# A change to a kernel

A Trainium2 kernel in raw Bass. Each change is traced through the code before it is run; then its result is given, and at the end why.

## The inputs

From the reference program:

~~~python
kernel_name = 'mk_conv_seq_d4_conv_nhwc768_r4_a6371a'
~~~

The reference program's inputs, by name, type and shape:

~~~text
x: float32 [4, 16, 16, 192]
L0_conv_norm1_g: float32 [192]
L0_conv_norm1_b: float32 [192]
L0_conv_qkv_w: float32 [192, 576]
L0_conv_qkv_b: float32 [576]
L0_conv_proj_w: float32 [192, 192]
L0_conv_proj_b: float32 [192]
L0_conv_rel_pos_h: float32 [27, 16]
L0_conv_rel_pos_w: float32 [27, 16]
L0_conv_norm2_g: float32 [192]
L0_conv_norm2_b: float32 [192]
L0_conv_mlp_w1: float32 [192, 768]
L0_conv_mlp_b1: float32 [768]
L0_conv_mlp_w2: float32 [768, 192]
L0_conv_mlp_b2: float32 [192]
L1_conv_wq: float32 [192, 576]
L1_conv_bq: float32 [576]
L1_conv_wk: float32 [192, 576]
L1_conv_bk: float32 [576]
L1_conv_wv: float32 [192, 576]
L1_conv_bv: float32 [576]
L1_conv_rel_pos_0: float32 [31, 48]
L1_conv_rel_pos_1: float32 [31, 48]
L1_conv_wo: float32 [576, 192]
L1_conv_bo: float32 [192]
L1_conv_ln1_scale: float32 [192]
L1_conv_ln1_offset: float32 [192]
L1_conv_ln2_scale: float32 [192]
L1_conv_ln2_offset: float32 [192]
L1_conv_w1: float32 [192, 768]
L1_conv_b1: float32 [768]
L1_conv_w2: float32 [768, 192]
L1_conv_b2: float32 [192]
L2_conv_g1: float32 [192]
L2_conv_beta1: float32 [192]
L2_conv_w_qkv: float32 [192, 576]
L2_conv_b_qkv: float32 [576]
L2_conv_w_proj: float32 [192, 192]
L2_conv_b_proj: float32 [192]
L2_conv_rel_pos_h: float32 [27, 16]
L2_conv_rel_pos_w: float32 [27, 16]
L2_conv_g2: float32 [192]
L2_conv_beta2: float32 [192]
L2_conv_w_fc1: float32 [192, 768]
L2_conv_b_fc1: float32 [768]
L2_conv_w_fc2: float32 [768, 192]
L2_conv_b_fc2: float32 [192]
L3_conv_w1: float32 [2, 8, 24, 24]
L3_conv_b1: float32 [2, 8, 24]
L3_conv_w2: float32 [2, 8, 24, 24]
L3_conv_b2: float32 [2, 8, 24]
~~~

## The kernel

This version passes the check below. Parts that the changes do not touch are left out, as marked.

~~~python
from contextlib import ExitStack
import numpy as np
import concourse.bass as bass
from concourse import mybir
F32 = mybir.dt.float32
F32R = mybir.dt.float32r
ALU = mybir.AluOpType
ACT = mybir.ActivationFunctionType
AX = mybir.AxisListType
NB, IMG, C = 4, 16, 192
TOK = IMG * IMG
NT = NB * TOK
TILES = NT // 128
CK = C // 2
HEADS, HALF = 12, 6
FF = 4 * C
FM = FF // 128
BIG = 1e30
EDGE = 14
STRIP_A = NB * IMG * 2
STRIP_B = NB * 2 * EDGE
NE = STRIP_A + STRIP_B
FREQ = IMG // 2 + 1
MODES = IMG * FREQ
MT = MODES // 2
NBLK, BS = 8, C // 8
SHRINK = 0.01
class Layer:
    def __init__(self, index, head_dim, window, eps, gelu):
        self.index, self.hd, self.win, self.eps, self.gelu = index, head_dim, window, eps, gelu
        self.split = head_dim == 16
        self.pads = IMG % window != 0
        self.dim = HEADS * head_dim
        self.scale = head_dim ** -0.5
        self.per_chunk = CK // head_dim
        self.chunks = HEADS // self.per_chunk
        self.bufs = 1 if self.split else 2
        self.slot = 32 if head_dim == 16 else 64
        self.vcol = 32 if head_dim == 16 else 52
        self.per_group = 128 // self.slot
# ... lines 41 to 45 left out
        self.pc = self.npad // 2
# ... lines 47 to 50 left out
        self.rows = self.max_row + parts
        self.aug_dmas = 5 if self.split else 3
        self.units = 5 if self.pads else 4
LAYERS = [Layer(0, 16, 14, 1e-5, ACT.Gelu), Layer(1, 48, 16, 1e-5, ACT.Gelu_apprx_tanh),
          Layer(2, 16, 14, 1e-6, ACT.Gelu)]
def key_constants(L):
    w, parts = L.win, 2 if L.split else 1
    n = TOK + L.pad_cols
    hot = np.zeros((w, parts, 2, n), np.float32)
    masks = np.zeros((5 if L.pads else 0, n), np.float32)
    ones = np.ones((parts, n), np.float32)
    for kh in range(IMG):
        for kw in range(IMG):
            j = kh * IMG + kw
            hot[w - 1 - kh % w, :, 0, j] = 1
            hot[w - 1 - kw % w, :, 1, j] = 1
            if L.pads:
                masks[kh // w, j] = 1
                masks[2 + kw // w, j] = 1
    for p in range(L.npad):
        kh, kw = divmod(p, w)
        j = TOK + p
        hot[w - 1 - kh, :, 0, j] = 1
        hot[w - 1 - kw, :, 1, j] = 1
        real_h, real_w = kh < IMG - w, kw < IMG - w
        if real_h and real_w:
            masks[0, j] = masks[1, j] = 1
        elif real_h:
            masks[3, j] = 1
        elif real_w:
            masks[1, j] = 1
        else:
            masks[4, j] = 1
    return np.ascontiguousarray(np.concatenate([hot.reshape(-1, n), masks, ones]))
def query_masks():
    m = np.zeros((5, IMG, IMG), np.float32)
    low = np.arange(IMG) < EDGE
    m[0, ~low, :] = -BIG
    m[1, low, :] = -BIG
    m[2, :, ~low] = -BIG
    m[3, :, low] = -BIG
    m[4, :EDGE, :EDGE] = -BIG
    return m.reshape(5, TOK)
def fourier():
    pos = np.arange(IMG)
    h, w, kh, kw = np.meshgrid(pos, pos, pos, np.arange(FREQ), indexing="ij")
    ang = 2 * np.pi * ((h * kh + w * kw) % IMG) / IMG
    cos, sin = np.cos(ang).reshape(TOK, MODES) / IMG, np.sin(ang).reshape(TOK, MODES) / IMG
    weight = np.tile(np.where((np.arange(FREQ) == 0) | (np.arange(FREQ) == FREQ - 1), 1.0, 2.0), IMG)
    fwd = np.concatenate([cos, -sin], 1)
    inv = np.stack([(cos * weight).T, (-sin * weight).T])
    fwd = fwd.reshape(2, 128, 2 * MODES).transpose(1, 0, 2)
    inv = inv.reshape(2, 2, MT, TOK).transpose(2, 1, 0, 3)
    return np.ascontiguousarray(fwd, np.float32), np.ascontiguousarray(inv, np.float32)
class Count:
    def __init__(self, nc, ctx, name, per_layer, step=1):
        self.sem = ctx.enter_context(nc.semaphore(name))
        self.base = [sum(per_layer[:i]) for i in range(len(per_layer) + 1)]
        self.step = step
    def at(self, layer, i):
        return self.sem, self.step * (self.base[layer] + i + 1)
RING = 6
MAX_BANK, SCORE_BANK, TR_BANK, O_BANK = (0, 1), (2, 3, 4), 5, (6, 7)
def attention_steps(L):
    n = L.index
    out = []
    def chunk_units(c):
        return [(kind, c, u) for kind in ("q", "k", "rh", "rw") for u in range(2)]
    if n == 0:
        out += [("ln", 0, 0, 0), ("ln", 0, 1, 2)]
    out += [("v", t, 0, 4 + 2 * (t % 2)) for t in range(TILES)]
    upfront = 1 if L.split else 2
    bank = 0
    for c in range(upfront):
        for unit in chunk_units(c):
            out.append((*unit, bank))
            bank = (bank + 1) % 6
        out += [("aug", h, 0, 0) for h in range(c * L.per_chunk, (c + 1) * L.per_chunk)]
    out += [("max", 0, 0, 0), ("maxT", 0, 0, 0), ("max", 1, 0, 0)]
    first = {0: 1, 1: 0, 2: 1}[n]
    later = [unit for c in range(upfront, L.chunks) for unit in chunk_units(c)]
    per_head = 3 if L.split else 4
    pending, ready, scored = None, upfront * L.per_chunk, 0
    waiting = list(range(ready, HEADS))
    def lay_out_heads():
        while waiting and waiting[0] < ready and waiting[0] - RING < scored:
            out.append(("aug", waiting.pop(0), 0, 0))
    for h in range(HEADS):
        quota = [per_head if h >= first else 0]
        def unit():
            nonlocal ready
            if later and quota[0]:
                quota[0] -= 1
                u = later.pop(0)
                out.append((*u, TR_BANK))
                if u[0] == "rw" and u[2] == 1:
                    ready = (u[1] + 1) * L.per_chunk
                    lay_out_heads()
        if h + 1 < HEADS:
            out.append(("maxT", h + 1, 0, 0))
        unit()
        out.append(("scores", h, 0, 0))
        scored = h + 1
        lay_out_heads()
        if pending is not None:
            out += [("norm", pending, 0, 0), ("norm", pending, 1, 0)]
            pending = None
        unit()
        if h + 2 < HEADS:
            out.append(("max", h + 2, 0, 0))
        unit()
        if h % 2:
            out.append(("pv", h - 1, 0, 0))
            unit()
        if (h + 1) % L.per_group == 0:
            out.append(("copy_o", h // L.per_group, 0, 0))
            pending = h // L.per_group
        unit() if h % 2 == 0 else None
    assert not later
    out += [("norm", pending, 0, 0), ("norm", pending, 1, 0)]
    out += [("proj", t, 0, t % 4) for t in range(4)] + [("ln", 1, 0, 4)]
    out += [("proj", t, 0, t % 4) for t in range(4, TILES)] + [("ln", 1, 1, 6)]
    out += [("up", m, 0, m % 4) for m in range(FM)]
    out += [("down", t, 0, 4 + t % 4) for t in range(4)]
    out += [("up", m, 1, (m + 2) % 4) for m in range(FM)]
    if n + 1 < len(LAYERS):
        out.append(("next_ln", 0, 0, 0))
    out += [("down", t, 0, 4 + t % 4) for t in range(4, TILES)]
    if n + 1 < len(LAYERS):
        out.append(("next_ln", 0, 1, 2))
    return out
def all_steps():
    for L in LAYERS:
        for step, i, u, bank in attention_steps(L):
            if step == "next_ln":
                yield LAYERS[L.index + 1], "ln", i, u, bank
            else:
                yield L, step, i, u, bank
def build(nc, io, out):
    with ExitStack() as ctx:
        _build(nc, ctx, io, out)
def _build(nc, ctx, io, out):
    def sb(where, name, shape, dt=F32):
        return where.enter_context(nc.sbuf_tensor(name, shape, dt))
    def count(name, per_layer, step=1):
        return Count(nc, ctx, name, per_layer, step)
    X = sb(ctx, "X", [128, TILES, C])
    XN = sb(ctx, "XN", [128, TILES, C])
    XT = sb(ctx, "XT", [CK, 2, NT])
    IDN = sb(ctx, "IDN", [128, 128])
    SEL = {s: sb(ctx, f"SEL{s}", [128, 128]) for s in (32, 64)}
    STAT = sb(ctx, "STAT", [128, TILES, 6])
    MV = sb(ctx, "MV", [128, TILES, 2])
    STD = sb(ctx, "STD", [128, TILES])
    RSTD = sb(ctx, "RSTD", [128, TILES])
    EPS = sb(ctx, "EPS", [128, 2])
    WQKV = sb(ctx, "WQKV", [CK, 2, 3 * max(L.dim for L in LAYERS)])
    COL = [sb(ctx, f"COL{L.index}", [128, 8 + 2 * L.chunks + FM]) for L in LAYERS]
    SKB = [sb(ctx, f"SKB{L.index}", [CK, L.chunks]) for L in LAYERS]
    VB = [sb(ctx, f"VB{L.index}", [128, L.dim]) for L in LAYERS]
    B2 = [sb(ctx, f"B2_{L.index}", [128, C]) for L in LAYERS]
    RB = [sb(ctx, f"RB{L.index}", [CK, 2, L.rel, L.per_chunk]) for L in LAYERS]
    PS = ctx.enter_context(nc.psum_tensor("PS", [128, 8, 512], F32))
    mem = []
    for L in LAYERS:
# ... lines 216 to 223 left out
        rw = L.per_chunk * L.win
# ... lines 225 to 235 left out
            m["PP"] = sb(attn, f"PP{n}", [L.pc, 2, 2, NE])
# ... lines 237 to 245 left out
        m["PT"] = sb(attn, f"PT{n}", [128, 2, 2, NT])
# ... lines 247 to 254 left out
    spectral.enter_context(nc.sbuf_tensor("under_mlp", [128, 11000], F32))
    FW = sb(spectral, "FW", [128, 2, 2 * MODES])
    GI = sb(spectral, "GI", [MT, 2, 2, TOK])
    WS = sb(spectral, "WS", [CK, 2, 2, 2, CK])
# ... lines 259 to 262 left out
    XF = sb(spectral, "XF", [CK, 2, 2, NB * MODES])
    O1 = sb(spectral, "O1", [CK, 2, 2, NB * MODES])
    O2 = sb(spectral, "O2", [MT, 2, NB, 2, 2, CK])
    SH = sb(spectral, "SH", [MT, 2, 2, 2 * C])
    Y = sb(spectral, "Y", [128, TILES, C])
    spectral.close()
    def per(f):
        return [f(L) for L in LAYERS] + [0]
    dve_step = ctx.enter_context(nc.semaphore("dve_step"))
    x_in = count("x_in", [1, 0, 0, 0], 16)
    const_in = count("const_in", [4 + 4 * 3, 0, 0, 0], 16)
    wqkv_in = count("wqkv_in", [1, 1, 1, 0], 16)
    wp_in = count("wp_in", [1, 1, 1, 0], 16)
    mlp_in = count("mlp_in", [2, 2, 2, 0], 16)
# ... lines 277 to 282 left out
    pad_values = count("pad_values", per(lambda L: 1 if L.pads else 0))
    pad_keys = count("pad_keys", per(lambda L: L.chunks if L.pads else 0))
    skb_done = count("skb_done", [1, 1, 1, 0])
# ... lines 286 to 289 left out
    xt_done = count("xt_done", [8, 8, 8, 0])
    v_psum = count("v_psum", [TILES] * 3 + [0])
    v_done = count("v_done", [TILES] * 3 + [0])
    two = per(lambda L: 2 * L.chunks)
    two_split = per(lambda L: 2 * L.chunks if L.split else 0)
    psum_of = {kind: count(kind + "_psum", two) for kind in ("q", "k", "rh", "rw")}
# ... lines 296 to 298 left out
    split_hi, split_lo = count("split_hi", two_split), count("split_lo", two_split)
# ... lines 300 to 306 left out
                  for p in (0, 1)]
    scores_psum = count("scores_psum", per(lambda L: HEADS * L.units))
    probs_done = count("probs_done", per(lambda L: HEADS * L.units))
    pv_done = count("pv_done", [HEADS // 2] * 3 + [0])
    o_copied = count("o_copied", per(lambda L: 2 * L.groups))
    sums_psum = count("sums_psum", per(lambda L: 2 * L.groups))
    sums_inv = count("sums_inv", per(lambda L: 2 * L.groups))
# ... lines 314 to 330 left out
    def aug_at(L, h):
        return aug_in[h % RING].at(L.index, (h // RING + 1) * L.aug_dmas - 1)
    def max_row_at(L, h):
        k = 2 if L.split else 1
        return max_row_in[h % 2].at(L.index, (h // 2 + 1) * k - 1)
    def chunk_read(L, c):
        return [aug_at(L, h) for h in range(c * L.per_chunk, (c + 1) * L.per_chunk)]
    def values(L, t, h):
        return mem[L.index]["V"][:, t, h * L.vcol:h * L.vcol + L.slot]
    def image(ap):
        return ap.rearrange("r (b y x) -> r b y x", b=NB, y=IMG)
    def rel_views(L, m, step, c, u, bank, low):
        rows = L.per_chunk * L.win
        tile = m["REL"][c % L.bufs][:, 2 * low + (step == "rw"), :]
        part = slice(8 * u, 8 * u + 8)
        if step == "rh":
            return image(tile)[:, :, part, :], PS[0:rows, bank, :].rearrange("r (y b x) -> r b y x", b=NB, y=8)
        return image(tile)[:, :, :, part], PS[0:rows, bank, :].rearrange("r (x b y) -> r b y x", b=NB, x=8)
    def raw(ap):
        return ap.bitcast(F32) if ap.dtype == F32R else ap
    block = ctx.enter_context(nc.Block())
    @block.sync
    def _(sp):
        sp.dma_start(X[:, :, :], io["x"].rearrange("(t p) c -> p t c", p=128)).then_inc(x_in.sem, 16)
        for dst, src in ((IDN[:, :], io["idn"]), (EPS[:, :], io["eps"]), (SEL[32][:, :], io["sel32"]),
                         (SEL[64][:, :], io["sel64"])):
            sp.dma_start(dst, src).then_inc(const_in.sem, 16)
        for L in LAYERS:
            n = L.index
            for dst, src in ((COL[n][:, :], io[f"col{n}"]), (VB[n][:, :], io[f"vb{n}"].partition_broadcast(128)),
                             (B2[n][:, :], io[f"b2_{n}"].partition_broadcast(128)),
                             (RB[n][:, :, :, :], io[f"rb{n}"])):
                sp.dma_start(dst, src).then_inc(const_in.sem, 16)
        def load_wqkv(n):
            sp.dma_start(WQKV[:, :, 0:3 * LAYERS[n].dim], io[f"wqkv{n}"]).then_inc(wqkv_in.sem, 16)
        def load_attention(L):
            n, m = L.index, mem[L.index]
            rows = L.rows - L.rel_row
            if L.split:
                sp.dma_start(m["KC32"][:, :], io[f"kc{n}"]).then_inc(masks_in.sem, 16)
                sp.dma_start(m["QM32"][:, :], io["qm"]).then_inc(masks_in.sem, 16)
            if n:
                sp.wait_ge(*x_end.at(n - 1, TILES - 1))
            sp.dma_start(m["WP"][:, :, :], io[f"wp{n}"]).then_inc(wp_in.sem, 16)
            if L.split:
                sp.wait_ge(*masks_cast.at(n, 1))
            for s in range(RING):
                kdst = raw(m["KA"][L.rel_row:L.rows, s, :])
                ksrc = raw(m["KC"][:, :]) if L.split else io[f"kc{n}"]
                sp.dma_start(kdst[:, 0:NT].rearrange("r (b t) -> r b t", b=NB),
                             ksrc[:, 0:TOK].unsqueeze(1).broadcast_to([rows, NB, TOK])).then_inc(aug_const.sem, 16)
                if L.split:
                    sp.dma_start(kdst[:, NT:], ksrc[:, TOK:]).then_inc(aug_const.sem, 16)
                    sp.dma_start(raw(m["QA"][L.mask_row:L.max_row, s, :]).rearrange("r (b t) -> r b t", b=NB),
                                 raw(m["QM"][:, :]).unsqueeze(1).broadcast_to([5, NB, TOK]))\
                        .then_inc(aug_const.sem, 16)
        load_wqkv(0)
        load_attention(LAYERS[0])
        for L, step, h, u, bank in all_steps():
            n, m = L.index, mem[L.index]
            if step == "aug":
# ... lines 392 to 420 left out
                for r, part in enumerate((m["NRH"], m["NRL"]) if L.split else (m["NR"],)):
                    sp.dma_start(raw(m["QA"][L.max_row + r:L.max_row + r + 1, s, :]), raw(part[:, p, :]))\
                        .then_inc(max_row_in[p].sem, 16)
            elif step == "scores" and h == HEADS - 1:
                sp.wait_ge(*scores_psum.at(n, L.units * HEADS - 1))
                sp.dma_start(m["W1"][:, :, :], io[f"w1_{n}"]).then_inc(mlp_in.sem, 16)
                sp.dma_start(m["W2"][:, :, :], io[f"w2_{n}"]).then_inc(mlp_in.sem, 16)
                if n + 1 < len(LAYERS):
# ... lines 429 to 446 left out
    def _(pool):
        def prepare(L):
# ... lines 449 to 456 left out
                ins = nc.gpsimd.memset(v[:, t, :, L.hd:L.hd + 1], 1.0)
            ins.then_inc(v_ones.sem, 1)
            if L.pads:
                pool.wait_ge(*const_in.at(0, 15))
                nc.gpsimd.memset(m["BV"][:, :, L.hd + 1:], 0.0)
                nc.gpsimd.memset(m["BV"][:, :, L.hd:L.hd + 1], 1.0)
                nc.gpsimd.tensor_copy(m["BV"][:, :, 0:L.hd],
# ... lines 464 to 470 left out
        for L, step, i, u, bank in all_steps():
# ... lines 472 to 507 left out
                .then_inc(s2_clamped.sem, 1)
    @block.scalar
    def _(act):
        act.wait_ge(*const_in.at(0, 15))
        for L, step, i, u, bank in all_steps():
            n, m = L.index, mem[L.index]
            if step == "ln":
# ... lines 515 to 523 left out
                                         scale=g[:, k:k + 1], bias=g[:, 2 + k:3 + k]).then_inc(xt_done.sem, 1)
            elif step in ("q", "k"):
                if i >= L.bufs and u == 0:
                    for wait in chunk_read(L, i - L.bufs):
                        act.wait_ge(*wait)
                act.wait_ge(*psum_of[step].at(n, 2 * i + u))
                dst = m[step][i % L.bufs][:, u * 512:(u + 1) * 512]
                if step == "q":
# ... lines 532 to 538 left out
            elif step == "rh" or (step == "rw" and L.split):
# ... lines 540 to 544 left out
                nc.scalar.activation(dst, src, ACT.Copy)\
                    .then_inc((rh_hi_done if step == "rh" else rw_hi_done).sem if L.split else rh_done.sem, 1)
            elif step == "scores":
                h = i
                if h >= 2:
                    act.wait_ge(*pv_done.at(n, h // 2 - 1))
                for k in range(L.units):
                    j = L.units * h + k
                    act.wait_ge(*scores_psum.at(n, j))
                    if k < 4:
                        dst, src = m["PT"][:, h % 2, k % 2, (k // 2) * 512:(k // 2 + 1) * 512], \
                            PS[:, SCORE_BANK[j % 3], :]
                    else:
                        dst, src = m["PP"][:, h % 2, :, :], PS[0:L.pc, SCORE_BANK[j % 3], 0:2 * NE]
                    nc.scalar.activation(dst, src, ACT.Exp).then_inc(probs_done.sem, 1)
            elif step == "copy_o":
                act.wait_ge(*pv_done.at(n, (i + 1) * L.per_group // 2 - 1))
                if i:
                    act.wait_ge(*o_done.at(n, 2 * i - 1))
                for k in range(2):
                    nc.scalar.activation(m["OS"][:, k, :], PS[:, O_BANK[k], :], ACT.Copy).then_inc(o_copied.sem, 1)
# ... lines 566 to 584 left out
    def _(dve):
        steps = [0]
        def link(ins):
            steps[0] += 1
            ins.then_inc(dve_step, 1)
            dve.wait_ge(dve_step, steps[0])
        dve.wait_ge(*x_in.at(0, 0))
        for L, step, i, u, bank in all_steps():
            n, m = L.index, mem[L.index]
            if step == "ln":
                s, tiles = i, range(4 * u, 4 * u + 4)
# ... lines 596 to 614 left out
            elif step == "v":
                t = i
                if t == 0:
                    dve.wait_ge(*const_in.at(0, 15))
                    dve.wait_ge(*v_ones.at(n, 0))
                    nc.vector.tensor_scalar(SKB[n][:, :], COL[n][0:CK, 8 + L.chunks:8 + 2 * L.chunks], L.scale,
                                            None, ALU.mult).then_inc(skb_done.sem, 1)
                dve.wait_ge(*v_psum.at(n, t))
                nh = HEADS if L.hd == 16 else HEADS // 2
                v = m["V"][:, t, 0:HEADS * L.vcol].rearrange("p (h d) -> p h d", h=HEADS)
                for g in range(HEADS // nh):
                    ins = nc.vector.tensor_tensor(
                        v[:, g * nh:(g + 1) * nh, 0:L.hd],
                        PS[:, bank + g, 0:nh * L.hd].rearrange("p (h d) -> p h d", h=nh),
                        VB[n][:, g * nh * L.hd:(g + 1) * nh * L.hd].rearrange("p (h d) -> p h d", h=nh), ALU.add)
                ins.then_inc(v_done.sem, 1)
            elif step == "k" and u == 0 and L.pads:
                if i:
                    for wait in chunk_read(L, i - 1):
                        dve.wait_ge(*wait)
                nc.vector.tensor_scalar(m["k"][0][:, NT:],
                                        COL[n][0:CK, 8 + L.chunks + i:9 + L.chunks + i].broadcast_to([CK, L.pad_cols]),
                                        L.scale, None, ALU.mult).then_inc(pad_keys.sem, 1)
# ... lines 638 to 649 left out
                nc.vector.tensor_copy(dst, src).then_inc(rw_done.sem, 1)
            elif step == "max":
                h = i
                if h >= 2:
                    dve.wait_ge(*maxT_psum.at(n, h - 2))
                for k in range(TILES):
                    j = TILES * h + k
                    dve.wait_ge(*max_psum.at(n, j))
                    nc.vector.tensor_reduce(m["NM"][:, h % 2, k:k + 1], PS[:, MAX_BANK[j % 2], 0:TOK + L.npad],
# ... lines 659 to 691 left out
        def shrink(u):
            b, mt = divmod(u, 2)
            dve.wait_ge(*s2_clamped.at(3, u))
            view = "p (c r k) -> p r c k"
            nc.vector.tensor_tensor(O2[:, mt, b, :, :, :], SH[:, 0, u % 2, :].rearrange(view, c=2, r=2),
                                    SH[:, 1, u % 2, :].rearrange(view, c=2, r=2), ALU.subtract)\
                .then_inc(s2_done.sem, 1)
# ... lines 699 to 712 left out
    def _(pe):
        free_by = {}
        def claim(bank, event):
            if bank in free_by:
                pe.wait_ge(*free_by[bank])
            free_by[bank] = event
        def mm(dst, lhsT, rhs, start, stop, loose=False):
            return nc.tensor.matmul(dst, lhsT, rhs, start=start, stop=stop, skip_group_check=loose)
        pe.wait_ge(*const_in.at(0, 15))
        for L, step, i, u, bank in all_steps():
            n, m, D = L.index, mem[L.index], L.dim
            if step == "ln":
# ... lines 725 to 731 left out
                    last.then_inc(xt_psum.sem, 1)
            elif step == "v":
                t = i
                if t == 0:
                    pe.wait_ge(*wqkv_in.at(n, 0))
                pe.wait_ge(*xt_done.at(n, 2 * (t // 4) + 1))
                wide = min(D, 288)
                for g in range(D // wide):
# ... lines 740 to 743 left out
                last.then_inc(v_psum.sem, 1)
            elif step in ("q", "k"):
                c, part = i, int(step == "k")
                claim(bank, (k_done if part else q_done).at(n, 2 * c + u))
                for k in range(2):
                    last = mm(PS[0:CK, bank, :], WQKV[:, k, part * D + c * CK:part * D + (c + 1) * CK],
                              XT[:, k, u * 512:(u + 1) * 512], k == 0, k == 1)
                last.then_inc(psum_of[step].sem, 1)
            elif step in ("rh", "rw"):
                c, axis = i, int(step == "rw")
                claim(bank, (rw_done if axis else rh_done).at(n, 2 * c + u))
                pe.wait_ge(*q_done.at(n, 2 * c + 1))
                rows = L.per_chunk * L.win
                qd = image(m["q"][c % L.bufs][:, :])
# ... lines 758 to 763 left out
            elif step == "max":
                h, s = i, i % RING
                pe.wait_ge(*aug_at(L, h))
                pe.wait_ge(*aug_const.at(n, const_rows[n] - 1))
                for k in range(TILES):
                    j, b = TILES * h + k, k // 2
                    claim(MAX_BANK[j % 2], max_done.at(n, j))
                    keys, wide = m["KA"][0:L.max_row, s, b * TOK:(b + 1) * TOK], TOK
# ... lines 772 to 781 left out
                nc.tensor.transpose(PS[0:TILES, TR_BANK, 0:128], m["NM"][:, h % 2, :], IDN[:, :])\
                    .then_inc(maxT_psum.sem, 1)
            elif step == "scores":
                h, s = i, i % RING
                pe.wait_ge(*max_row_at(L, h))
                for k in range(4):
                    j = L.units * h + k
                    claim(SCORE_BANK[j % 3], probs_done.at(n, j))
                    for b in (2 * (k // 2), 2 * (k // 2) + 1):
                        k0 = b * TOK + (k % 2) * 128
                        last = mm(PS[:, SCORE_BANK[j % 3], (b % 2) * TOK:(b % 2 + 1) * TOK],
                                  m["KA"][:, s, k0:k0 + 128], m["QA"][:, s, b * TOK:(b + 1) * TOK], True, True)
                    last.then_inc(scores_psum.sem, 1)
                if L.pads:
                    j = L.units * h + 4
                    claim(SCORE_BANK[j % 3], probs_done.at(n, j))
                    q = image(m["QA"][:, s, :])
                    for pc in range(2):
                        keys = m["KA"][:, s, NT + pc * L.pc:NT + (pc + 1) * L.pc]
                        dst = PS[0:L.pc, SCORE_BANK[j % 3], pc * NE:(pc + 1) * NE]
                        mm(dst[:, 0:STRIP_A], keys, q[:, :, :, EDGE:], True, True)
                        last = mm(dst[:, STRIP_A:], keys, q[:, :, EDGE:, 0:EDGE], True, True)
                    last.then_inc(scores_psum.sem, 1)
            elif step == "pv":
                pair = (i, i + 1)
                if i % L.per_group == 0:
                    for k in range(2):
                        claim(O_BANK[k], o_copied.at(n, 2 * (i // L.per_group) + k))
                pe.wait_ge(*probs_done.at(n, L.units * (i + 2) - 1))
                if L.pads and i == 0:
                    pe.wait_ge(*pad_values.at(n, 0))
                o = {(h, k): PS[h % L.per_group * L.slot:(h % L.per_group + 1) * L.slot, O_BANK[k], :]
                     for h in pair for k in range(2)}
                for b in range(NB):
                    for kc in range(2):
                        for h in pair:
                            last = mm(o[h, b // 2][:, (b % 2) * TOK:(b % 2 + 1) * TOK], values(L, 2 * b + kc, h),
                                      m["PT"][:, h % 2, kc, b * TOK:(b + 1) * TOK],
                                      b % 2 == 0 and kc == 0, kc == 1, True)
                if L.pads:
                    na, nb = STRIP_A // 2, STRIP_B // 2
                    for k in range(2):
                        for pc in range(2):
# ... lines 825 to 871 left out
        for bank in range(8):
# ... lines 873 to 906 left out
def _pack(inputs):
    def f(name):
        return np.asarray(inputs[name])
    def cols(v, parts):
        return v.reshape(-1, parts).T
    def rows(w, parts):
        return w.reshape(-1, parts, w.shape[-1]).transpose(1, 0, 2)
# ... lines 914 to 917 left out
    for L, (prefix, keys) in zip(LAYERS, names):
        n = L.index
        g1, o1, g2, o2, rh, rw, wp, bp, w1, b1, w2, b2 = (f(prefix + k) for k in keys.split())
# ... lines 921 to 925 left out
        col = np.zeros((128, 8 + 2 * L.chunks + FM), np.float32)
        at = 0
# ... lines 928 to 934 left out
        rb = np.zeros((L.per_chunk, L.hd, 2, L.rel, L.per_chunk), np.float32)
# ... lines 936 to 944 left out
    for slot, row in ((32, 16), (64, 48)):
        sel = np.zeros((128, 128), np.float32)
# ... lines 947 to 949 left out
    arrays["eps"] = np.tile(np.array([1e-5, 1e-6], np.float32), (128, 1))
    arrays["fwd"], arrays["inv"] = fourier()
    per = CK // BS
# ... lines 953 to 961 left out
def kernel(**inputs):
    import concourse.bacc as _bacc
    from concourse.bass_utils import run_bass_kernel_spmd as _run
    nc = _bacc.Bacc("TRN2", target_bir_lowering=False, num_devices=1)
    arrays = _pack(inputs)
    io = {k: nc.dram_tensor(f"in_{k}", v.shape, F32, kind="ExternalInput").ap() for k, v in arrays.items()}
    out = nc.dram_tensor("out_y", (NT, C), F32, kind="ExternalOutput").ap()
    build(nc, io, out)
    r = _run(nc, [{f"in_{k}": v for k, v in arrays.items()}], core_ids=[0])
    return r.results[0]["out_y"].reshape(NB, IMG, IMG, C)
~~~

## The check

Each version is built for the chip and then run in the instruction-level simulator with its race detector on. The run must end, and the outputs must be finite and agree with the reference within bounds. A version can fail by a data race, a semaphore race, a deadlock, NaN or inf, wrong values, a read of memory that it has not written, or a refusal by the build. The simulator fills memory that was never written with NaN and refuses most reads of bytes that still belong to an earlier tile.

## Change 1, to the kernel above

~~~diff
--- before.py
+++ after.py
@@ -51,6 +51,7 @@
         self.rows = self.max_row + parts
         self.aug_dmas = 5 if self.split else 3
         self.units = 5 if self.pads else 4
+        self.per_pair = 2 if self.split else 8
 LAYERS = [Layer(0, 16, 14, 1e-5, ACT.Gelu), Layer(1, 48, 16, 1e-5, ACT.Gelu_apprx_tanh),
           Layer(2, 16, 14, 1e-6, ACT.Gelu)]
 def key_constants(L):
@@ -111,63 +112,75 @@
         return self.sem, self.step * (self.base[layer] + i + 1)
 RING = 6
 MAX_BANK, SCORE_BANK, TR_BANK, O_BANK = (0, 1), (2, 3, 4), 5, (6, 7)
+def alternate(main, extra):
+    taken = 0
+    for i, step in enumerate(main):
+        yield step, False
+        while taken * len(main) < (i + 1) * len(extra):
+            yield extra[taken], True
+            taken += 1
+def spread(main, extra):
+    return [step for step, _ in alternate(main, extra)] if main else extra
 def attention_steps(L):
     n = L.index
     out = []
     def chunk_units(c):
         return [(kind, c, u) for kind in ("q", "k", "rh", "rw") for u in range(2)]
     if n == 0:
-        out += [("ln", 0, 0, 0), ("ln", 0, 1, 2)]
-    out += [("v", t, 0, 4 + 2 * (t % 2)) for t in range(TILES)]
+        out.append(("ln", 0, 0, 0))
     upfront = 1 if L.split else 2
+    early = [("q", 0, 0), ("k", 0, 0)]
+    out += [(*unit, 4 + k) for k, unit in enumerate(early)]
+    out.append(("ln", 0, 1, 2))
     bank = 0
     for c in range(upfront):
         for unit in chunk_units(c):
-            out.append((*unit, bank))
-            bank = (bank + 1) % 6
+            if unit not in early:
+                out.append((*unit, bank))
+                bank = (bank + 1) % 4
         out += [("aug", h, 0, 0) for h in range(c * L.per_chunk, (c + 1) * L.per_chunk)]
-    out += [("max", 0, 0, 0), ("maxT", 0, 0, 0), ("max", 1, 0, 0)]
-    first = {0: 1, 1: 0, 2: 1}[n]
-    later = [unit for c in range(upfront, L.chunks) for unit in chunk_units(c)]
-    per_head = 3 if L.split else 4
-    pending, ready, scored = None, upfront * L.per_chunk, 0
-    waiting = list(range(ready, HEADS))
+    out += [("v", t, 0, 4 + 2 * (t % 2)) for t in range(TILES)]
+    units = [unit for c in range(upfront, L.chunks) for unit in chunk_units(c)]
+    if L.split:
+        out += [(*units.pop(0), k) for k in range(4)]
+    for h in range(2):
+        out += [("max", h, k, 0) for k in range(4)] + [("maxT", h, 0, 0)]
+    waiting = list(range(upfront * L.per_chunk, HEADS))
+    ready, scored = upfront * L.per_chunk, 0
     def lay_out_heads():
         while waiting and waiting[0] < ready and waiting[0] - RING < scored:
             out.append(("aug", waiting.pop(0), 0, 0))
-    for h in range(HEADS):
-        quota = [per_head if h >= first else 0]
-        def unit():
-            nonlocal ready
-            if later and quota[0]:
-                quota[0] -= 1
-                u = later.pop(0)
-                out.append((*u, TR_BANK))
-                if u[0] == "rw" and u[2] == 1:
-                    ready = (u[1] + 1) * L.per_chunk
+    finished = []
+    for h in range(0, HEADS, 2):
+        main = [("scores", a, k, 0) for a in (h, h + 1) for k in range(L.units)]
+        main += [("pv", h, k, 0) for k in range(L.units if L.pads else NB)]
+        maxima = []
+        if h + 2 < HEADS:
+            for a in (h + 2, h + 3):
+                maxima += [("max", a, k, 0) for k in range(4)] + [("maxT", a, 0, 0)]
+        mine, units = units[:L.per_pair], units[L.per_pair:]
+        extra = [(*unit, TR_BANK) for unit in mine]
+        for k, norm in enumerate(finished):
+            extra.insert(min(1 + 3 * k, len(extra)), norm)
+        finished = []
+        fill = spread(maxima, extra)
+        for step, filled in alternate(main, fill):
+            if not filled:
+                out.append(step)
+                if step[0] == "scores" and step[2] == L.units - 1:
+                    scored = step[1] + 1
                     lay_out_heads()
-        if h + 1 < HEADS:
-            out.append(("maxT", h + 1, 0, 0))
-        unit()
-        out.append(("scores", h, 0, 0))
-        scored = h + 1
-        lay_out_heads()
-        if pending is not None:
-            out += [("norm", pending, 0, 0), ("norm", pending, 1, 0)]
-            pending = None
-        unit()
-        if h + 2 < HEADS:
-            out.append(("max", h + 2, 0, 0))
-        unit()
-        if h % 2:
-            out.append(("pv", h - 1, 0, 0))
-            unit()
-        if (h + 1) % L.per_group == 0:
-            out.append(("copy_o", h // L.per_group, 0, 0))
-            pending = h // L.per_group
-        unit() if h % 2 == 0 else None
-    assert not later
-    out += [("norm", pending, 0, 0), ("norm", pending, 1, 0)]
+            else:
+                out.append(step)
+                if step[0] == "rw" and step[2] == 1:
+                    ready = (step[1] + 1) * L.per_chunk
+                    lay_out_heads()
+        if (h + 2) % L.per_group == 0:
+            g = h // L.per_group
+            out.append(("copy_o", g, 0, 0))
+            finished = [("norm", g, 0, 0), ("norm", g, 1, 0)]
+    out += finished
+    assert not units and not waiting
     out += [("proj", t, 0, t % 4) for t in range(4)] + [("ln", 1, 0, 4)]
     out += [("proj", t, 0, t % 4) for t in range(4, TILES)] + [("ln", 1, 1, 6)]
     out += [("up", m, 0, m % 4) for m in range(FM)]
@@ -176,8 +189,6 @@
     if n + 1 < len(LAYERS):
         out.append(("next_ln", 0, 0, 0))
     out += [("down", t, 0, 4 + t % 4) for t in range(4, TILES)]
-    if n + 1 < len(LAYERS):
-        out.append(("next_ln", 0, 1, 2))
     return out
 def all_steps():
     for L in LAYERS:
@@ -270,7 +281,8 @@
         return [f(L) for L in LAYERS] + [0]
     dve_step = ctx.enter_context(nc.semaphore("dve_step"))
     x_in = count("x_in", [1, 0, 0, 0], 16)
-    const_in = count("const_in", [4 + 4 * 3, 0, 0, 0], 16)
+    first_in = count("first_in", [3, 0, 0, 0], 16)
+    const_in = count("const_in", [2 + 4 * 3 - 1, 0, 0, 0], 16)
     wqkv_in = count("wqkv_in", [1, 1, 1, 0], 16)
     wp_in = count("wp_in", [1, 1, 1, 0], 16)
     mlp_in = count("mlp_in", [2, 2, 2, 0], 16)
@@ -307,7 +319,7 @@
                   for p in (0, 1)]
     scores_psum = count("scores_psum", per(lambda L: HEADS * L.units))
     probs_done = count("probs_done", per(lambda L: HEADS * L.units))
-    pv_done = count("pv_done", [HEADS // 2] * 3 + [0])
+    pv_done = count("pv_done", per(lambda L: HEADS // 2 * L.units))
     o_copied = count("o_copied", per(lambda L: 2 * L.groups))
     sums_psum = count("sums_psum", per(lambda L: 2 * L.groups))
     sums_inv = count("sums_inv", per(lambda L: 2 * L.groups))
@@ -352,15 +364,8 @@
     @block.sync
     def _(sp):
         sp.dma_start(X[:, :, :], io["x"].rearrange("(t p) c -> p t c", p=128)).then_inc(x_in.sem, 16)
-        for dst, src in ((IDN[:, :], io["idn"]), (EPS[:, :], io["eps"]), (SEL[32][:, :], io["sel32"]),
-                         (SEL[64][:, :], io["sel64"])):
-            sp.dma_start(dst, src).then_inc(const_in.sem, 16)
-        for L in LAYERS:
-            n = L.index
-            for dst, src in ((COL[n][:, :], io[f"col{n}"]), (VB[n][:, :], io[f"vb{n}"].partition_broadcast(128)),
-                             (B2[n][:, :], io[f"b2_{n}"].partition_broadcast(128)),
-                             (RB[n][:, :, :, :], io[f"rb{n}"])):
-                sp.dma_start(dst, src).then_inc(const_in.sem, 16)
+        for dst, src in ((IDN[:, :], io["idn"]), (EPS[:, :], io["eps"]), (COL[0][:, :], io["col0"])):
+            sp.dma_start(dst, src).then_inc(first_in.sem, 16)
         def load_wqkv(n):
             sp.dma_start(WQKV[:, :, 0:3 * LAYERS[n].dim], io[f"wqkv{n}"]).then_inc(wqkv_in.sem, 16)
         def load_attention(L):
@@ -385,6 +390,14 @@
                                  raw(m["QM"][:, :]).unsqueeze(1).broadcast_to([5, NB, TOK]))\
                         .then_inc(aug_const.sem, 16)
         load_wqkv(0)
+        for L in LAYERS:
+            n = L.index
+            for dst, src in ((RB[n][:, :, :, :], io[f"rb{n}"]), (VB[n][:, :], io[f"vb{n}"].partition_broadcast(128)),
+                             (B2[n][:, :], io[f"b2_{n}"].partition_broadcast(128)),
+                             (COL[n][:, :], io[f"col{n}"]))[:3 if n == 0 else 4]:
+                sp.dma_start(dst, src).then_inc(const_in.sem, 16)
+        for slot in SEL:
+            sp.dma_start(SEL[slot][:, :], io[f"sel{slot}"]).then_inc(const_in.sem, 16)
         load_attention(LAYERS[0])
         for L, step, h, u, bank in all_steps():
             n, m = L.index, mem[L.index]
@@ -421,7 +434,7 @@
                 for r, part in enumerate((m["NRH"], m["NRL"]) if L.split else (m["NR"],)):
                     sp.dma_start(raw(m["QA"][L.max_row + r:L.max_row + r + 1, s, :]), raw(part[:, p, :]))\
                         .then_inc(max_row_in[p].sem, 16)
-            elif step == "scores" and h == HEADS - 1:
+            elif step == "scores" and h == HEADS - 1 and u == L.units - 1:
                 sp.wait_ge(*scores_psum.at(n, L.units * HEADS - 1))
                 sp.dma_start(m["W1"][:, :, :], io[f"w1_{n}"]).then_inc(mlp_in.sem, 16)
                 sp.dma_start(m["W2"][:, :, :], io[f"w2_{n}"]).then_inc(mlp_in.sem, 16)
@@ -457,7 +470,7 @@
                 ins = nc.gpsimd.memset(v[:, t, :, L.hd:L.hd + 1], 1.0)
             ins.then_inc(v_ones.sem, 1)
             if L.pads:
-                pool.wait_ge(*const_in.at(0, 15))
+                pool.wait_ge(*const_in.at(0, 12))
                 nc.gpsimd.memset(m["BV"][:, :, L.hd + 1:], 0.0)
                 nc.gpsimd.memset(m["BV"][:, :, L.hd:L.hd + 1], 1.0)
                 nc.gpsimd.tensor_copy(m["BV"][:, :, 0:L.hd],
@@ -508,7 +521,7 @@
                 .then_inc(s2_clamped.sem, 1)
     @block.scalar
     def _(act):
-        act.wait_ge(*const_in.at(0, 15))
+        act.wait_ge(*first_in.at(0, 2))
         for L, step, i, u, bank in all_steps():
             n, m = L.index, mem[L.index]
             if step == "ln":
@@ -524,8 +537,12 @@
                                          scale=g[:, k:k + 1], bias=g[:, 2 + k:3 + k]).then_inc(xt_done.sem, 1)
             elif step in ("q", "k"):
                 if i >= L.bufs and u == 0:
-                    for wait in chunk_read(L, i - L.bufs):
-                        act.wait_ge(*wait)
+                    act.wait_ge(*psum_of["rw"].at(n, 2 * (i - L.bufs) + 1))
+                    if L.split:
+                        act.wait_ge(*split_lo.at(n, 2 * (i - 1) + 1))
+                    else:
+                        for wait in chunk_read(L, i - L.bufs):
+                            act.wait_ge(*wait)
                 act.wait_ge(*psum_of[step].at(n, 2 * i + u))
                 dst = m[step][i % L.bufs][:, u * 512:(u + 1) * 512]
                 if step == "q":
@@ -545,20 +562,19 @@
                 nc.scalar.activation(dst, src, ACT.Copy)\
                     .then_inc((rh_hi_done if step == "rh" else rw_hi_done).sem if L.split else rh_done.sem, 1)
             elif step == "scores":
-                h = i
+                h, k = i, u
                 if h >= 2:
-                    act.wait_ge(*pv_done.at(n, h // 2 - 1))
-                for k in range(L.units):
-                    j = L.units * h + k
-                    act.wait_ge(*scores_psum.at(n, j))
-                    if k < 4:
-                        dst, src = m["PT"][:, h % 2, k % 2, (k // 2) * 512:(k // 2 + 1) * 512], \
-                            PS[:, SCORE_BANK[j % 3], :]
-                    else:
-                        dst, src = m["PP"][:, h % 2, :, :], PS[0:L.pc, SCORE_BANK[j % 3], 0:2 * NE]
-                    nc.scalar.activation(dst, src, ACT.Exp).then_inc(probs_done.sem, 1)
+                    act.wait_ge(*pv_done.at(n, L.units * (h // 2 - 1) + (2 * (k // 2) + 1 if k < 4 else 4)))
+                j = L.units * h + k
+                act.wait_ge(*scores_psum.at(n, j))
+                if k < 4:
+                    dst, src = m["PT"][:, h % 2, k % 2, (k // 2) * 512:(k // 2 + 1) * 512], \
+                        PS[:, SCORE_BANK[j % 3], :]
+                else:
+                    dst, src = m["PP"][:, h % 2, :, :], PS[0:L.pc, SCORE_BANK[j % 3], 0:2 * NE]
+                nc.scalar.activation(dst, src, ACT.Exp).then_inc(probs_done.sem, 1)
             elif step == "copy_o":
-                act.wait_ge(*pv_done.at(n, (i + 1) * L.per_group // 2 - 1))
+                act.wait_ge(*pv_done.at(n, (i + 1) * L.per_group // 2 * L.units - 1))
                 if i:
                     act.wait_ge(*o_done.at(n, 2 * i - 1))
                 for k in range(2):
@@ -589,6 +605,7 @@
             ins.then_inc(dve_step, 1)
             dve.wait_ge(dve_step, steps[0])
         dve.wait_ge(*x_in.at(0, 0))
+        dve.wait_ge(*first_in.at(0, 2))
         for L, step, i, u, bank in all_steps():
             n, m = L.index, mem[L.index]
             if step == "ln":
@@ -615,10 +632,8 @@
             elif step == "v":
                 t = i
                 if t == 0:
-                    dve.wait_ge(*const_in.at(0, 15))
                     dve.wait_ge(*v_ones.at(n, 0))
-                    nc.vector.tensor_scalar(SKB[n][:, :], COL[n][0:CK, 8 + L.chunks:8 + 2 * L.chunks], L.scale,
-                                            None, ALU.mult).then_inc(skb_done.sem, 1)
+                    dve.wait_ge(*const_in.at(0, 12))
                 dve.wait_ge(*v_psum.at(n, t))
                 nh = HEADS if L.hd == 16 else HEADS // 2
                 v = m["V"][:, t, 0:HEADS * L.vcol].rearrange("p (h d) -> p h d", h=HEADS)
@@ -628,10 +643,14 @@
                         PS[:, bank + g, 0:nh * L.hd].rearrange("p (h d) -> p h d", h=nh),
                         VB[n][:, g * nh * L.hd:(g + 1) * nh * L.hd].rearrange("p (h d) -> p h d", h=nh), ALU.add)
                 ins.then_inc(v_done.sem, 1)
+            elif step == "q" and i == 0 and u == 0:
+                if n:
+                    dve.wait_ge(*const_in.at(0, 12))
+                nc.vector.tensor_scalar(SKB[n][:, :], COL[n][0:CK, 8 + L.chunks:8 + 2 * L.chunks], L.scale,
+                                        None, ALU.mult).then_inc(skb_done.sem, 1)
             elif step == "k" and u == 0 and L.pads:
                 if i:
-                    for wait in chunk_read(L, i - 1):
-                        dve.wait_ge(*wait)
+                    dve.wait_ge(*split_lo.at(n, 2 * (i - 1) + 1))
                 nc.vector.tensor_scalar(m["k"][0][:, NT:],
                                         COL[n][0:CK, 8 + L.chunks + i:9 + L.chunks + i].broadcast_to([CK, L.pad_cols]),
                                         L.scale, None, ALU.mult).then_inc(pad_keys.sem, 1)
@@ -650,9 +669,9 @@
                 nc.vector.tensor_copy(dst, src).then_inc(rw_done.sem, 1)
             elif step == "max":
                 h = i
-                if h >= 2:
+                if h >= 2 and u == 0:
                     dve.wait_ge(*maxT_psum.at(n, h - 2))
-                for k in range(TILES):
+                for k in range(2 * u, 2 * u + 2):
                     j = TILES * h + k
                     dve.wait_ge(*max_psum.at(n, j))
                     nc.vector.tensor_reduce(m["NM"][:, h % 2, k:k + 1], PS[:, MAX_BANK[j % 2], 0:TOK + L.npad],
@@ -718,7 +737,7 @@
             free_by[bank] = event
         def mm(dst, lhsT, rhs, start, stop, loose=False):
             return nc.tensor.matmul(dst, lhsT, rhs, start=start, stop=stop, skip_group_check=loose)
-        pe.wait_ge(*const_in.at(0, 15))
+        pe.wait_ge(*first_in.at(0, 2))
         for L, step, i, u, bank in all_steps():
             n, m, D = L.index, mem[L.index], L.dim
             if step == "ln":
@@ -732,8 +751,6 @@
                     last.then_inc(xt_psum.sem, 1)
             elif step == "v":
                 t = i
-                if t == 0:
-                    pe.wait_ge(*wqkv_in.at(n, 0))
                 pe.wait_ge(*xt_done.at(n, 2 * (t // 4) + 1))
                 wide = min(D, 288)
                 for g in range(D // wide):
@@ -744,6 +761,8 @@
                 last.then_inc(v_psum.sem, 1)
             elif step in ("q", "k"):
                 c, part = i, int(step == "k")
+                pe.wait_ge(*wqkv_in.at(n, 0))
+                pe.wait_ge(*xt_done.at(n, 2 * u + 1))
                 claim(bank, (k_done if part else q_done).at(n, 2 * c + u))
                 for k in range(2):
                     last = mm(PS[0:CK, bank, :], WQKV[:, k, part * D + c * CK:part * D + (c + 1) * CK],
@@ -751,6 +770,8 @@
                 last.then_inc(psum_of[step].sem, 1)
             elif step in ("rh", "rw"):
                 c, axis = i, int(step == "rw")
+                if n + i + u == 0:
+                    pe.wait_ge(*const_in.at(0, 12))
                 claim(bank, (rw_done if axis else rh_done).at(n, 2 * c + u))
                 pe.wait_ge(*q_done.at(n, 2 * c + 1))
                 rows = L.per_chunk * L.win
@@ -765,7 +786,7 @@
                 h, s = i, i % RING
                 pe.wait_ge(*aug_at(L, h))
                 pe.wait_ge(*aug_const.at(n, const_rows[n] - 1))
-                for k in range(TILES):
+                for k in range(2 * u, 2 * u + 2):
                     j, b = TILES * h + k, k // 2
                     claim(MAX_BANK[j % 2], max_done.at(n, j))
                     keys, wide = m["KA"][0:L.max_row, s, b * TOK:(b + 1) * TOK], TOK
@@ -782,43 +803,43 @@
                 nc.tensor.transpose(PS[0:TILES, TR_BANK, 0:128], m["NM"][:, h % 2, :], IDN[:, :])\
                     .then_inc(maxT_psum.sem, 1)
             elif step == "scores":
-                h, s = i, i % RING
+                h, k, s = i, u, i % RING
                 pe.wait_ge(*max_row_at(L, h))
-                for k in range(4):
-                    j = L.units * h + k
-                    claim(SCORE_BANK[j % 3], probs_done.at(n, j))
+                j = L.units * h + k
+                claim(SCORE_BANK[j % 3], probs_done.at(n, j))
+                if k < 4:
                     for b in (2 * (k // 2), 2 * (k // 2) + 1):
                         k0 = b * TOK + (k % 2) * 128
                         last = mm(PS[:, SCORE_BANK[j % 3], (b % 2) * TOK:(b % 2 + 1) * TOK],
                                   m["KA"][:, s, k0:k0 + 128], m["QA"][:, s, b * TOK:(b + 1) * TOK], True, True)
-                    last.then_inc(scores_psum.sem, 1)
-                if L.pads:
-                    j = L.units * h + 4
-                    claim(SCORE_BANK[j % 3], probs_done.at(n, j))
+                else:
                     q = image(m["QA"][:, s, :])
                     for pc in range(2):
                         keys = m["KA"][:, s, NT + pc * L.pc:NT + (pc + 1) * L.pc]
                         dst = PS[0:L.pc, SCORE_BANK[j % 3], pc * NE:(pc + 1) * NE]
                         mm(dst[:, 0:STRIP_A], keys, q[:, :, :, EDGE:], True, True)
                         last = mm(dst[:, STRIP_A:], keys, q[:, :, EDGE:, 0:EDGE], True, True)
-                    last.then_inc(scores_psum.sem, 1)
+                last.then_inc(scores_psum.sem, 1)
             elif step == "pv":
                 pair = (i, i + 1)
-                if i % L.per_group == 0:
+                if i % L.per_group == 0 and u == 0:
                     for k in range(2):
                         claim(O_BANK[k], o_copied.at(n, 2 * (i // L.per_group) + k))
-                pe.wait_ge(*probs_done.at(n, L.units * (i + 2) - 1))
-                if L.pads and i == 0:
-                    pe.wait_ge(*pad_values.at(n, 0))
+                pe.wait_ge(*probs_done.at(n, L.units * (i + 1) + (2 * (u // 2) + 1 if u < 4 else 4)))
                 o = {(h, k): PS[h % L.per_group * L.slot:(h % L.per_group + 1) * L.slot, O_BANK[k], :]
                      for h in pair for k in range(2)}
-                for b in range(NB):
+                if u < NB:
+                    b = u
+                    if i == 0 and u == 0:
+                        pe.wait_ge(*v_done.at(n, TILES - 1))
                     for kc in range(2):
                         for h in pair:
                             last = mm(o[h, b // 2][:, (b % 2) * TOK:(b % 2 + 1) * TOK], values(L, 2 * b + kc, h),
                                       m["PT"][:, h % 2, kc, b * TOK:(b + 1) * TOK],
                                       b % 2 == 0 and kc == 0, kc == 1, True)
-                if L.pads:
+                else:
+                    if i == 0:
+                        pe.wait_ge(*pad_values.at(n, 0))
                     na, nb = STRIP_A // 2, STRIP_B // 2
                     for k in range(2):
                         for pc in range(2):
~~~

### Trace

1. Hunks in order.
- `per_pair` is 2 (split) or 8.
- `alternate` and `spread` are new. `attention_steps` is rewritten: early q/k on banks 4 and 5, second `ln` after them, `v` after the upfront chunks, `max`, `scores` and `pv` cut into units carried in `u`, and `next_ln 0 1` dropped.
- `const_in` goes from 16 to 13 DMAs, with a new `first_in` of 3.
- `pv_done` is now 6*units per layer.
- SP reorders the constant loads and gates W1/W2 on the last score unit.
- Pool waits `const_in` 12.
- ACT waits `first_in`. Its q/k reuse waits change, scores run one unit at a time, and the `copy_o` index changes.
- DVE moves SKB to q(0,0), changes the pad-key wait, and does max in pairs.
- PE moves the wqkv, xt and const waits, and max, scores and pv run per unit.

2. DMA counts. `first_in` gets IDN, EPS and COL0, so at(0,2)=48. `const_in` gets 3+4+4 from the layers plus two SEL, 13 in all, and at(0,12)=208 equals the total. A wait on the total cannot be met by a subset, so no partial-count hazard of the sort the Trainium skill's DMA page describes.

3. Who reads constants without a wait? PE reads RB first at rh(0,0) of layer 0, where `if n + i + u == 0:` waits 208. SEL is read at norm, later on PE. DVE reads VB after the wait in `v`, and COL1 after `if n: dve.wait_ge(*const_in.at(0, 12))`. ACT never waits `const_in`, yet reads COL1 in layer 1's `ln`. Is that ordered? ACT consumes layer 0's rh PSUM counts, and PE produced those after its own wait of 208. The chain orders COL1 and COL2. COL0 comes under `first_in`.

4. Layer heads. Layer 0 runs ln(0,0) on banks 0,1, then q00 on 4, k00 on 5, ln(0,1) on 2,3. Layer n+1 gets ln(0,0) as `next_ln` inside layer n, and ln(0,1) in its own list, so dropping the second `next_ln` loses nothing. q00 waits `xt_done.at(n, 1)`, which is the first half's two XT writes; u=1 waits index 3. `xt_done` order stays (0,0),(0,1),(1,0),(1,1).

5. Could ACT's early q00 write land on MLP memory of the layer before? Layer n's last `down` matmuls precede q00 on PE, and the TensorE page says matmuls complete in program order, so `psum_of["q"]` implies those reads are over. DVE's pad-key write comes after its own down-7 step, which consumes that PSUM result. The allocation itself is in left-out lines; on the printed order the write is safe.

6. SKB. DVE writes it at q(0,0) before any pad key. DVE waits there only on DMA, so no cycle with ACT's k00 arises.

7. Banks upfront. q01..rw01 take 0,1,2,3,0,1 through `claim`. `v` takes 4/6, with two banks each in layer 1 (4,5 and 6,7). Split layers then put q10,q11,k10,k11 on 0..3. Every later `claim` waits on the previous user's event, and those events come from earlier steps.

8. Buffer reuse in split layers, bufs=1. ACT q chunk 1 now waits `psum_of["rw"].at(n, 1)`, after which the rel matmuls no longer read q, and `split_lo.at(n, 1)`, the last split of chunk 0. Is it enough to drop `chunk_read`? The fp32 q/k bytes have as readers the matmuls and the splits. The hi/lo tiles read by the aug DMAs are written in left-out lines, as are the rel tiles (ACT's five lines before the Copy), and whether those keep their own `chunk_read` wait is not printed. This is the open place. Layer 1 keeps `chunk_read` in the else branch.

9. Units of split layers: eight later, four popped, leaving rh10,rh11,rw10,rw11. Pair 0 takes two rh, pair 2 two rw, so `ready`=12 in pair 2. Heads 6.. are laid out when head-6 < scored. Heads 6 to 9 are out by the end of pair 2, and max 6,7 are in pair 4. Head 10 needs scored 5, reached in pair 4, and max 10 is in pair 8. Head 11 follows in pair 4 too.

10. Layer 1: chunks 2..5 are 32 units, 8 per pair over pairs 0,2,4,6. Chunk 2 (heads 4,5) finishes in pair 0; max 4,5 are in pair 2. Chunk 5 (heads 10,11) finishes in pair 6, max in pair 8. Both asserts hold. `alternate` always empties its extra list, because at the last trip the bound is len(extra).

11. Deadlock? A wait would have to name a later step. aug h waits on scores h-6, already listed. scores h wait on max_row h, listed in pair h-2 or in the prelude. ACT scores wait on pv of the previous pair. DVE max h at u=0 waits maxT h-2. All point backward.

12. Does max_row of h+2 meet the wait for h, given one semaphore per parity? `alternate` yields the main step first, so scores(h,0) precedes maxT(h+2) on PE. In a split pair with 15 main and 12 fill, maxT(h+3) is fill 11, emitted after main 13; scores(h+1,0) is main 5. PE has waited for h before the later DMA's source can exist, so the increments stay apart.

13. PT reuse. ACT unit k writes half k//2, read by pv u = 2*(k//2) and the next. Head 2, k=0 waits index units*0+1, k=2 waits 3, k=4 waits 4. For the last pair, h=10, k=3 gives units*4+3. Correct counts.

14. pv side. u=0 of pair 0 waits `probs_done` at units+1: head 1's units 0 and 1, and by ACT order head 0's all. u=2 waits units+3, u=4 waits units+4. `v_done` 7 is waited before V is read, and `pad_values` before BV at u=4. The increment after the branch lies among left-out lines; its printed neighbours keep their indentation.

15. Accumulation. The PSUM page says a starting matmul clears its bank within the quadrants written. Heads sit at 32 or 64 partition slots, so quadrants differ; start occurs at even b with kc=0, banks 6 then 7, and the pad matmuls follow at u=4. Sequence unchanged.

16. copy_o. Group 0 of split: 1*4//2*5-1 = 9, the tenth pv unit. Layer 1: 1*2//2*4-1 = 3. Norms of group g enter the next pair's extras, before the next copy_o, whose wait is `o_done` 2i-1. Last norms are appended at the end.

17. MAX banks. Units u cover tiles 2u,2u+1, j runs 0..7 per head, `claim` waits tile j-2, and DVE reduces the same pairs. W1/W2 load after u = units-1 of head 11, with q, k, v and max already listed.

18. Weighing. No printed line shows an unordered access, a wrong count or a cycle. The riskiest access is ACT's overwrite of chunk 0's q/k, closed by `act.wait_ge(*split_lo.at(n, 2 * (i - 1) + 1))` together with the rw wait. If it fails, a race on the hi/lo or rel tiles would be likeliest. The forecast is a pass.

Verdict before the run: it passes the check (chance of passing: 77 in 100).

### Result

The version passed the check.

## Why change 1 passed

A near version failed with a data race:

~~~text
RaceCondition: Single-core race (core 0)
READ(WQKV) without proper synchronization with prior op WRITE(WQKV) that updates wqkv_in to 16, but this READ only waited on wqkv_in >= 0. The prior op is SDMA packets on HWDGE queue of SP (qSPDynamicHW) engines 0,1,2,3,4,5,6,7,8,9,10,11,12,13,14,15 (#4 on engine 0).
Prior Instruction I-56 :  SP DMACopy out=[dt.float32@WQKV_set:[[3456, 96], [1728, 2], [1, 576]]] in=[dt.float32@in_wqkv0_set:[[576, 192], [1, 1], [1, 576]]] queue=qSPDynamicHW mode=Copy oob_is_err=True cce_op=AluOpType.bypass single_packet=False ant_dge_precooked=False  update:S[wqkv_in]+=16
[cut]
~~~

From that version to this one:

~~~diff
--- before.py
+++ after.py
@@ -128,11 +128,15 @@
         return [(kind, c, u) for kind in ("q", "k", "rh", "rw") for u in range(2)]
     if n == 0:
-        out += [("ln", 0, 0, 0), ("ln", 0, 1, 2)]
+        out.append(("ln", 0, 0, 0))
     upfront = 1 if L.split else 2
+    early = [("q", 0, 0), ("k", 0, 0)]
+    out += [(*unit, 4 + k) for k, unit in enumerate(early)]
+    out.append(("ln", 0, 1, 2))
     bank = 0
     for c in range(upfront):
         for unit in chunk_units(c):
-            out.append((*unit, bank))
-            bank = (bank + 1) % 4
+            if unit not in early:
+                out.append((*unit, bank))
+                bank = (bank + 1) % 4
         out += [("aug", h, 0, 0) for h in range(c * L.per_chunk, (c + 1) * L.per_chunk)]
     out += [("v", t, 0, 4 + 2 * (t % 2)) for t in range(TILES)]
@@ -186,6 +190,4 @@
         out.append(("next_ln", 0, 0, 0))
     out += [("down", t, 0, 4 + t % 4) for t in range(4, TILES)]
-    if n + 1 < len(LAYERS):
-        out.append(("next_ln", 0, 1, 2))
     return out
 def all_steps():
@@ -750,6 +752,4 @@
             elif step == "v":
                 t = i
-                if t == 0:
-                    pe.wait_ge(*wqkv_in.at(n, 0))
                 pe.wait_ge(*xt_done.at(n, 2 * (t // 4) + 1))
                 wide = min(D, 288)
@@ -762,4 +762,6 @@
             elif step in ("q", "k"):
                 c, part = i, int(step == "k")
+                pe.wait_ge(*wqkv_in.at(n, 0))
+                pe.wait_ge(*xt_done.at(n, 2 * u + 1))
                 claim(bank, (k_done if part else q_done).at(n, 2 * c + u))
                 for k in range(2):
~~~

The easiest place to break was the first read of WQKV. In the kernel before the change, `v` led each layer's projections, and its `if t == 0: pe.wait_ge(*wqkv_in.at(n, 0))` covered every q and k matmul behind it on PE. The new step list puts q and k ahead of `v`, so that wait would come too late.

The near version shows this. Its `v` already stands after the upfront chunks, yet the wait is still inside `v`. The simulator reports a READ of WQKV that waited only on `wqkv_in >= 0`, while the SP DMACopy of `in_wqkv0` raises the semaphore to 16. The cut message does not name the reader; it is likely the first q matmul of layer 0.

In the passing version each q or k step opens with `pe.wait_ge(*wqkv_in.at(n, 0))`, which is 16, 32 and 48 for the three layers. `v` needs no wait of its own, since the same PE stream has passed this one. The neighbouring `pe.wait_ge(*xt_done.at(n, 2 * u + 1))` guards XT in the same way; dropping that line alone was not run.

The rule comes from the message and the code; the Trainium skill's DMA page agrees that data has landed only at the full increment.

On a chip. No chip run of this version is shown, and a pass in the simulator leaves that open.

The trace in hindsight. The forecast held, but the deciding wait was never tested: step 1 only lists "PE moves the wqkv, xt and const waits", and step 4 checks `xt_done` for q00 without asking who orders the WQKV load. Step 18 chose the chunk-0 overwrite as the riskiest access instead.

The recounts stand: 13 constant DMAs make 208, the split `copy_o` index is 9, and fill 11 follows main 13. Step 8's doubt about the hi/lo and rel tiles, and step 14's about the `pv_done` increment, rested on left-out lines; the pass settles both for the simulator. Step 11's claim about `aug` and step 5's about allocation also leaned on unprinted lines.

To carry over. When steps on one engine are reordered, list each wait that an earlier step used to make for later ones, and check that the new first reader of each DMA-loaded buffer makes it or is ordered after it, by the same stream or by a chain through another engine.
